# Last group's tail: part of the bias addition moved from TensorE to VectorE, and the first transposes, residual add and statistics started inside the last LSTM unit

A Trainium2 kernel in raw Bass, reviewed for correctness before it was run.

## The reference

~~~python
import numpy as np
import jax
import jax.numpy as jnp
def _softmax(x, axis=-1):
    return jax.nn.softmax(x, axis=axis)
def _gelu(x):
    return jax.nn.gelu(x, approximate=True)
def _silu(x):
    return jax.nn.silu(x)
def _sigmoid(x):
    return jax.nn.sigmoid(x)
def _layernorm(x, axis=-1, eps=1e-05):
    m = jnp.mean(x, axis=axis, keepdims=True)
    v = jnp.var(x, axis=axis, keepdims=True)
    return (x - m) / jnp.sqrt(v + eps)
def _scatter_add(tgt, idx, src, axis=0):
    return tgt.at[idx].add(src)
def _segment_sum(src, seg, n):
    return jax.ops.segment_sum(src, seg, n)
kernel_name = 'mk_adj_preln_d2_adj_r2_b007f1'
def setup_inputs(seed: int=0):
    np.random.seed(seed)
    _w = jnp.asarray
    def _rec_inputs():
        import jax
        import jax.numpy as jnp
        _gk = jax.random.key(seed)
        x = -0.000125 + 0.9999 * jax.random.normal(jax.random.fold_in(_gk, 1), (64, 128, 128), jnp.float32)
        _w = (1.0 + jnp.arange(128, dtype=jnp.float32)) ** (-0.5)
        _w = _w / _w.mean()
        _pij = jnp.clip(0.125 * _w[:, None] * _w[None, :], 0.0, 1.0)
        _a = jax.random.uniform(jax.random.fold_in(_gk, 2), (128, 128)) < _pij
        _a = jnp.logical_or(_a, jnp.swapaxes(_a, -1, -2))
        _a = jnp.logical_or(_a, jnp.eye(128, dtype=bool))
        _af = _a.astype(jnp.float32)
        _af = _af * jax.random.uniform(jax.random.fold_in(_gk, 3), (128, 128), jnp.float32, 0.05, 0.000488281)
        adj = _af
        return (x, adj)
    x, adj = _rec_inputs()
    def _L0_gnn_setup():
        import jax, jax.numpy as jnp
        import numpy as np
        B, T, D, H = (64, 1024, 128, 128)
        MAX_SKIP = 4
        def _lstm_last(Wih, Whh, bih, bhh, xs):
            N, _, Hd = xs.shape
            bias = bih + bhh
            def step(carry, x_t):
                h, c = carry
                g = x_t @ Wih.T + h @ Whh.T + bias
                i, f, gg, o = jnp.split(g, 4, axis=-1)
                c = jax.nn.sigmoid(f) * c + jax.nn.sigmoid(i) * jnp.tanh(gg)
                h = jax.nn.sigmoid(o) * jnp.tanh(c)
                return ((h, c), None)
            init = (jnp.zeros((N, Hd), xs.dtype), jnp.zeros((N, Hd), xs.dtype))
            (h_last, _), _ = jax.lax.scan(step, init, jnp.swapaxes(xs, 0, 1))
            return h_last
        key = jax.random.key(seed)
        ks = jax.random.split(key, 8)
        s = 0.05
        x = jax.random.normal(ks[0], (B, T, D), jnp.float32)
        adj = jax.random.uniform(ks[1], (T, T), jnp.float32) / T
        Wg0 = jax.random.normal(ks[2], (D, H), jnp.float32) * s
        bg0 = jnp.zeros((H,), jnp.float32)
        Wg1 = jax.random.normal(ks[3], (H, H), jnp.float32) * s
        bg1 = jnp.zeros((H,), jnp.float32)
        Wih = jax.random.normal(ks[4], (MAX_SKIP, 4 * H, H), jnp.float32) * s
        Whh = jax.random.normal(ks[5], (MAX_SKIP, 4 * H, H), jnp.float32) * s
        bih = jax.random.normal(ks[6], (MAX_SKIP, 4 * H), jnp.float32) * s
        bhh = jax.random.normal(ks[7], (MAX_SKIP, 4 * H), jnp.float32) * s
        return dict(x=x, adj=adj, Wg0=Wg0, bg0=bg0, Wg1=Wg1, bg1=bg1, Wih=Wih, Whh=Whh, bih=bih, bhh=bhh)
    _L0_gnn_all = _L0_gnn_setup()
    _L0_gnn_in = {k: v for k, v in _L0_gnn_all.items() if k in ('Wg0', 'bg0', 'Wg1', 'bg1', 'Wih', 'Whh', 'bih', 'bhh')}
    del _L0_gnn_all
    def _L1_gnn_setup():
        import jax, jax.numpy as jnp
        import numpy as np
        B, J, F_IN, F_OUT = (8192, 17, 128, 128)
        key = jax.random.key(seed)
        k1, k2, k3, k4 = jax.random.split(key, 4)
        gain = 1.414
        bound = gain * np.sqrt(6.0 / (F_IN + F_OUT))
        W = jax.random.uniform(k2, (3, F_IN, F_OUT), dtype=jnp.float32, minval=-bound, maxval=bound)
        stdv = 1.0 / np.sqrt(F_OUT)
        bias = jax.random.uniform(k4, (F_OUT,), dtype=jnp.float32, minval=-stdv, maxval=stdv)
        return {'x': jax.random.normal(k1, (B, J, F_IN), dtype=jnp.float32), 'W': W, 'adj': jax.random.uniform(k3, (J, J), dtype=jnp.float32), 'bias': bias}
    _L1_gnn_all = _L1_gnn_setup()
    _L1_gnn_in = {k: v for k, v in _L1_gnn_all.items() if k in ('W', 'bias')}
    del _L1_gnn_all
    return {'x': x, 'adj': adj, 'L0_gnn_Wg0': _L0_gnn_in['Wg0'], 'L0_gnn_bg0': _L0_gnn_in['bg0'], 'L0_gnn_Wg1': _L0_gnn_in['Wg1'], 'L0_gnn_bg1': _L0_gnn_in['bg1'], 'L0_gnn_Wih': _L0_gnn_in['Wih'], 'L0_gnn_Whh': _L0_gnn_in['Whh'], 'L0_gnn_bih': _L0_gnn_in['bih'], 'L0_gnn_bhh': _L0_gnn_in['bhh'], 'L1_gnn_W': _L1_gnn_in['W'], 'L1_gnn_bias': _L1_gnn_in['bias']}
def reference(x, adj, L0_gnn_Wg0, L0_gnn_bg0, L0_gnn_Wg1, L0_gnn_bg1, L0_gnn_Wih, L0_gnn_Whh, L0_gnn_bih, L0_gnn_bhh, L1_gnn_W, L1_gnn_bias):
    import jax
    import jax.numpy as jnp
    def _L0_gnn_ref(x, adj, Wg0, bg0, Wg1, bg1, Wih, Whh, bih, bhh):
        import jax, jax.numpy as jnp
        import numpy as np
        B, T, D, H = (64, 1024, 128, 128)
        MAX_SKIP = 4
        def _lstm_last(Wih, Whh, bih, bhh, xs):
            N, _, Hd = xs.shape
            bias = bih + bhh
            def step(carry, x_t):
                h, c = carry
                g = x_t @ Wih.T + h @ Whh.T + bias
                i, f, gg, o = jnp.split(g, 4, axis=-1)
                c = jax.nn.sigmoid(f) * c + jax.nn.sigmoid(i) * jnp.tanh(gg)
                h = jax.nn.sigmoid(o) * jnp.tanh(c)
                return ((h, c), None)
            init = (jnp.zeros((N, Hd), xs.dtype), jnp.zeros((N, Hd), xs.dtype))
            (h_last, _), _ = jax.lax.scan(step, init, jnp.swapaxes(xs, 0, 1))
            return h_last
        h = jax.nn.relu(jnp.einsum('ts,bsh->bth', adj, x @ Wg0 + bg0))
        h = jax.nn.relu(jnp.einsum('ts,bsh->bth', adj, h @ Wg1 + bg1))
        Bv, Tv, Hd = h.shape
        for p in range(1, MAX_SKIP + 1):
            nw = Tv // p
            wins = h[:, :nw * p, :].reshape(Bv * nw, p, Hd)
            last = _lstm_last(Wih[p - 1], Whh[p - 1], bih[p - 1], bhh[p - 1], wins)
            idx = jnp.arange(nw) * p + (p - 1)
            h = h.at[:, idx, :].set(last.reshape(Bv, nw, Hd))
        return h
    def _L1_gnn_ref(x, W, adj, bias):
        import jax, jax.numpy as jnp
        import numpy as np
        B, J, F_IN, F_OUT = (8192, 17, 128, 128)
        adj_0 = jnp.diag(jnp.diagonal(adj))
        adj_1 = jnp.triu(adj, k=1)
        adj_2 = jnp.tril(adj, k=-1)
        h = jnp.einsum('bjf,kfo->kbjo', x, W)
        out = jnp.einsum('ij,bjo->bio', adj_0, h[0]) + jnp.einsum('ij,bjo->bio', adj_1, h[1]) + jnp.einsum('ij,bjo->bio', adj_2, h[2])
        return out + bias[None, None, :]
    h = jnp.maximum(_layernorm(x, axis=-1), 0.0)
    x = x + _L0_gnn_ref(h, adj, L0_gnn_Wg0, L0_gnn_bg0, L0_gnn_Wg1, L0_gnn_bg1, L0_gnn_Wih, L0_gnn_Whh, L0_gnn_bih, L0_gnn_bhh)
    h = jnp.maximum(_layernorm(x, axis=-1), 0.0)
    x = x + _L1_gnn_ref(h, L1_gnn_W, adj, L1_gnn_bias)
    return x
_drawn_inputs = setup_inputs
def setup_inputs(seed=0):
    import zlib
    import numpy as np
    out = dict(_drawn_inputs(seed))
    spreads = {'L0_gnn_bg0': (0.0, 0.8), 'L0_gnn_bg1': (0.0, 0.8)}
    factors = {'L0_gnn_Wg0': 6.16,
     'L0_gnn_Wg1': 3.951,
     'L0_gnn_Wih': 2.943,
     'L0_gnn_Whh': 8.0,
     'L0_gnn_bih': 3.232,
     'L0_gnn_bhh': 3.281}
    for name, (base, spread) in spreads.items():
        noise = np.random.default_rng([zlib.crc32(name.encode()), seed]).standard_normal(out[name].shape)
        drawn = base * np.exp(spread * noise) if base else spread * noise
        out[name] = jnp.asarray(drawn.astype(out[name].dtype))
    for name, factor in factors.items():
        out[name] = (out[name] * factor).astype(out[name].dtype)
    return out
~~~

## The kernel before

This version passed the check below.

Parts that the change does not touch are left out, as marked.

~~~python
from collections import namedtuple
from contextlib import ExitStack
import concourse.bass as bass
from concourse import mybir
F32 = mybir.dt.float32
F32R = mybir.dt.float32r
ALU = mybir.AluOpType
ACT = mybir.ActivationFunctionType
B, T, D = 64, 128, 128
G = 16
GROUPS = B // G
HB = G // 2
STREAMS = 2
PACK = 512 // T
QUARTERS = 4
HBANKS = HB // PACK
EPS = 1e-5
PARTS = 3
SIDES = 2
QUADS = G // PACK
I, F, C, O = range(4)
FIRST_STEP = (I, C, O)
LATER_STEP = (I, C, F, O)
F_READ = LATER_STEP.index(F) + 1
SKIPS = (1, 2, 3, 4)
def lstm_units():
    units = []
    for p in SKIPS:
        chunks = max(1, (T // p) * HB // 512)
        nw = (T // p) // chunks
        for c in range(chunks):
            for j in range(p):
                for s in range(STREAMS):
                    units.append((p, s, j, c * nw, nw, FIRST_STEP if j == 0 else LATER_STEP))
    return units
UNITS = lstm_units()
GATES_BEFORE = [sum(len(u[5]) for u in UNITS[:k]) for k in range(len(UNITS) + 1)]
GATES = GATES_BEFORE[-1]
def ends_last_skip(k):
    p, s, j = UNITS[k][:3]
    return p == SKIPS[-1] and j == p - 1
STEPS_OF = [2 if u[5] == FIRST_STEP else 3 if ends_last_skip(k) else 4 for k, u in enumerate(UNITS)]
STEPS_BEFORE = [sum(STEPS_OF[:k]) for k in range(len(UNITS) + 1)]
STEPS = STEPS_BEFORE[-1]
def last_unit(k, s):
    return next((n for n in range(k - 1, -1, -1) if UNITS[n][1] == s), None)
LAST_OF = [last_unit(len(UNITS), s) for s in range(STREAMS)]
LOWS = len(UNITS) - STREAMS
WARM = 16
TURN, VALUE, SUM, FORGET = "turn", "value", "sum", "forget"
Piece = namedtuple("Piece", ["what", "n", "s", "after"])
Plan = namedtuple("Plan", [
    "at",
    "f_after",
    "quads",
    "between",
    "mid",
    "late",
])
FILL = {4: 6, 9: 6, 15: 5}
LOW, OWN, ADD, CENTRE, SHIFT = "low", "own", "add", "centre", "shift"
LAST = QUADS - 1
ON_SCALAR = QUADS // 2
START = {(1, 1): (Piece(TURN, 0, 1, None),), (1, 3): (Piece(SUM, -1, 0, None),),
# ... lines 65 to 72 left out
         (13, 3): (Piece(TURN, 3, 0, (FORGET, 12)),), (14, 3): (Piece(SUM, 2, 1, (FORGET, 13)),)}
START_F = {6: (SUM, 0), 7: (VALUE, 6), 10: (VALUE, 8), 11: (VALUE, 9), 12: (VALUE, 10), 13: (VALUE, 11)}
START_BETWEEN = {0: ((LOW, 0),), 1: ((ADD, -1),), 14: ((ADD, 2),)}
START_MID = {0: ((OWN, -1),), 4: ((LOW, 1),), 5: ((ADD, 0),), 7: ((OWN, 1),), 8: ((LOW, 2),),
             9: ((ADD, 1),), 12: ((OWN, 2),), 13: ((LOW, 3),)}
START_LATE = {4: ((OWN, 0),), 5: ((CENTRE, 2), (SHIFT, 0)), 6: ((SHIFT, 1), (SHIFT, 2))}
STEADY = Plan(
    at={**START, (15, 1): (Piece(VALUE, 12, 0, (TURN, 3)),), (16, 3): (Piece(VALUE, 13, 1, (SUM, 2)),),
        (17, 3): (Piece(VALUE, 14, 0, (FORGET, 16)),), (18, 3): (Piece(VALUE, 15, 1, (FORGET, 17)),)},
    f_after={**START_F, 16: (VALUE, 12), 17: (VALUE, 13), 18: (VALUE, 14), 19: (VALUE, 15)},
    quads=QUADS, between=START_BETWEEN, mid=START_MID, late={**START_LATE, 9: ((CENTRE, 3), (SHIFT, 3))})
LATE = Plan(at=START, f_after={**START_F, 16: (TURN, 3), 17: (SUM, 2)}, quads=LAST,
            between=START_BETWEEN, mid=START_MID, late={**START_LATE, 9: ((CENTRE, 3),)})
PLANS = (None,) + (GROUPS - 2) * (STEADY,) + (LATE,)
def shifted(g, q):
    return QUADS * g + q < QUADS * (GROUPS - 2) + LAST
def present(g, n):
    return g > 0 or n >= 0
POOL_SKIPS = 3
LATE_HIGH_AT = {6: ("wi",), 7: ("wh",), 16: ("wl",), 17: ("bias",)}
LATE_LOW_AT = {7: ("wi",), 9: ("wh",), 18: ("wl", "bias")}
LATE_ROW_AT = 20
LATE_ORDER = ("wi", "wh", "wl", "bias")
CELL_EARLY = (1, 2, 15)
LN_STATS_AT = {3: range(0, 3), 5: range(3, 5), 6: range(5, 9), 10: range(9, 12), 11: range(12, G)}
LN_COMBINE_AT = 11
LN_APPLY_AT = {12: (0, 1), 16: (2, 3, 4), 17: (5, 6, 7), 18: (8, 9, 10), 19: (11, 12, 13), 20: (14, 15)}
FIRST_STATS_AT = {4 + k: range(3 * k, min(3 * k + 3, G)) for k in range(6)}
FIRST_COMBINE_AT = 10
FIRST_APPLY_AT = {12 + k: (2 * k, 2 * k + 1) for k in range(G // 2)}
LN_RELU_AT = {18: 0, 20: 1}
def program(nc, x_tbd, adj_t, adj_diag, wg0, bg0_col, wg1, bg1, wih_t, whh_t, bih_t, bhh_t, w_l1, bias, out_tbd):
    with ExitStack() as ctx:
        def sb(name, shape, dt=F32):
            return ctx.enter_context(nc.sbuf_tensor(name, shape, dt))
        def sem(name):
            return ctx.enter_context(nc.semaphore(name))
        X = sb("X", [T, B, D])
        H0 = sb("H0", [T, G, D])
        H3 = sb("H3", [T, G, D])
        HTH = sb("HTH", [128, 2, PACK * T], F32R)
        HTL = sb("HTL", [128, 2, PACK * T], F32R)
        U = sb("U", [128, STREAMS, HB * T])
        Z = sb("Z", [128, STREAMS, HB * T])
        Y = sb("Y", [T, STREAMS, HB * D])
        HH = sb("HH", [128, STREAMS, T, HB], F32R)
        HL = sb("HL", [128, STREAMS, T, HB], F32R)
        HF = sb("HF", [128, STREAMS, HB // 2, T, 2])
        SH = sb("SH", [128, STREAMS, 512], F32R)
        SL = sb("SL", [128, STREAMS, 512], F32R)
        GT = sb("GT", [128, STREAMS, 4, 512])
        CS = sb("CS", [128, STREAMS, 512])
        IC = sb("IC", [128, STREAMS, 512])
        TC = sb("TC", [128, STREAMS, 512])
        HT = sb("HT", [128, STREAMS, 512])
        WI = sb("WI", [D, 4, 4 * D])
        WH = sb("WH", [D, 3, 4 * D])
        WIH = sb("WIH", [D, 4, 4 * D], F32R)
        WIL = sb("WIL", [D, 4, 4 * D], F32R)
        WHH = sb("WHH", [D, 3, 4 * D], F32R)
        WHL = sb("WHL", [D, 3, 4 * D], F32R)
        ADJ = sb("ADJ", [T, T])
        ADJ2 = sb("ADJ2", [T, SIDES, T])
        DIAG = sb("DIAG", [T, 1])
# ... lines 137 to 139 left out
        WLH = sb("WLH", [D, PARTS, D], F32R)
        WLL = sb("WLL", [D, PARTS, D], F32R)
# ... lines 142 to 144 left out
        BIAS = sb("BIAS", [T, D])
        BIASH = sb("BIASH", [T, D], F32R)
        BIAS2 = sb("BIAS2", [T, D], F32R)
        TWO = sb("TWO", [T, T], F32R)
        BI = sb("BI", [D, 16])
        BH = sb("BH", [D, 16])
        BG = sb("BG", [D, 16])
        ONES = sb("ONES", [T, D])
        IDENT = sb("IDENT", [128, 128])
# ... lines 154 to 160 left out
        LN = sb("LN", [T, 5, G])
        VE2 = sb("VE2", [T, G])
        RS2 = sb("RS2", [T, G])
        NHALF = sb("NHALF", [T, G])
        PS = ctx.enter_context(nc.psum_tensor("PS", [128, 8, 512], F32))
# ... lines 166 to 221 left out
        COMBINE = 5
# ... lines 223 to 226 left out
        def windows(h, s, p, j, w0, nw):
            first = p * w0 + j
            return h[:, s, first:first + p * (nw - 1) + 1:p, :]
        def full_windows(s, p, j, w0, nw):
            first = p * w0 + j
            return HF[:, s, :, first:first + p * (nw - 1) + 1:p, :].rearrange("p c w e -> p w c e")
        def as_pairs(ap):
            return ap.rearrange("p w (c e) -> p w c e", e=2)
        def late_parts(what):
            if what == "wi":
                return WI[:, POOL_SKIPS, :], WIH[:, POOL_SKIPS, :], WIL[:, POOL_SKIPS, :]
            if what == "wh":
                return WH[:, POOL_SKIPS - 1, :], WHH[:, POOL_SKIPS - 1, :], WHL[:, POOL_SKIPS - 1, :]
            if what == "wl":
                return WL1[:, :, :], WLH[:, :, :], WLL[:, :, :]
            return BIAS[:, :], BIASH[:, :], BIAS2[:, :]
        def values(q):
            return (WI, WH)[q % 2]
        def quad(q):
            return slice(q * PACK, (q + 1) * PACK)
        def wait_apart(eng, sem, count, met, met_count):
            count = count if isinstance(count, int) else eng.snap(count)
            eng.wait_ge(met, met_count)
            eng.wait_ge(sem, count)
        block = ctx.enter_context(nc.Block())
        @block.sync
        def _(sp):
            for q in range(QUARTERS):
                part = slice(q * G // QUARTERS, (q + 1) * G // QUARTERS)
                sp.dma_start(X[:, part, :], x_tbd[:, part, :]).then_inc(x_quarter[q], 16)
                if q == 0:
                    sp.dma_start(ADJ[:, :], adj_t).then_inc(w_adj, 16)
            sp.dma_start(WG0[:, :], wg0).then_inc(w_gcn, 16)
            sp.dma_start(BG0[:, :], bg0_col).then_inc(w_gcn, 16)
            sp.dma_start(WG1[:, :], wg1).then_inc(w_gcn, 16)
            sp.dma_start(BG1[:, :], bg1.rearrange("(a n) -> a n", a=1).broadcast_to([T, D])).then_inc(w_gcn, 16)
            sp.dma_start(BI[:, :], bih_t).then_inc(w_gcn, 16)
            sp.dma_start(BH[:, :], bhh_t).then_inc(w_gcn, 16)
            sp.dma_start(WI[:, :, :], wih_t).then_inc(w_ih, 16)
            sp.dma_start(WH[:, :, :], whh_t).then_inc(w_hh, 16)
            sp.dma_start(WL1[:, :, :], w_l1).then_inc(w_late, 16)
            sp.dma_start(DIAG[:, :], adj_diag).then_inc(w_late, 16)
            sp.dma_start(BIAS[:, :], bias.rearrange("(a n) -> a n", a=1).broadcast_to([T, D])).then_inc(w_late, 16)
            for g in range(1, GROUPS):
                sp.dma_start(X[:, g * G:(g + 1) * G, :], x_tbd[:, g * G:(g + 1) * G, :]).then_inc(x_rest, 16)
            def store(i):
                for q in range(QUADS):
                    halves = ((0, PACK // 2), (PACK // 2, PACK)) if i == GROUPS - 1 and q == LAST else ((0, PACK),)
                    for n, (lo, hi) in enumerate(halves):
                        if shifted(i, q):
                            sp.wait_ge(shifted_x, QUADS * i + q + 1)
                        sp.wait_ge(out_ready, QUADS * i + q + 1 + n)
                        part = slice(i * G + q * PACK + lo, i * G + q * PACK + hi)
                        sp.dma_start(out_tbd[:, part, :], X[:, part, :]).then_inc(stored, 16)
            for i in range(GROUPS):
                store(i)
            sp.wait_ge(stored, 16 * (GROUPS * QUADS + 1))
        @block.gpsimd
        def _(pool):
            pool.memset(ONES[:, :], 1.0).then_inc(consts, 1)
            pool.memset(NHALF[:, :], -0.5).then_inc(consts, 1)
            pool.memset(IDENT[:, :], 0.0).then_inc(consts, 1)
            pool.wait_ge(consts, 3)
# ... lines 290 to 334 left out
        def _(pe):
            def graph_u(s, g, batches=range(HB)):
                first = isinstance(g, int) and g == 0
                if not first:
# ... lines 339 to 373 left out
            def unit(k, i, plan):
                p, s, j, w0, nw, gates = UNITS[k]
                prev = last_unit(k, s)
                n = nw * HB
                if prev is None:
                    pe.wait_ge(h_high, 2 * HBANKS * i + HBANKS * (s + 1))
                    pe.wait_ge(h_low, 2 * HBANKS * i + HBANKS * s + 1)
                if s == 0 and j == 0 and w0 == 0 and isinstance(i, int) and i == 0:
                    if p <= POOL_SKIPS:
                        pe.wait_ge(split_w, 4 * p - 2)
                    else:
                        pe.wait_ge(late_low, 2)
                x_high, x_low = windows(HH, s, p, j, w0, nw), windows(HL, s, p, j, w0, nw)
                if isinstance(i, int) and i == 0 and k in FILL:
                    for n_fill in range(FILL[k]):
                        pe.matmul(bank(0, F)[:, 0:T], ONES[:, :], ONES[:, :], start=True, stop=True)
                for m, q in enumerate(gates):
                    for piece in plan.at.get((k, m), ()) if plan else ():
                        last_piece(piece, i - 1)
                    if plan and q == F and k in plan.f_after:
                        wait_read(plan.f_after[k], i - 1)
                    if j == 0 and p > 1 and m == 0:
                        pe.wait_ge(lstm_step, STEPS * i + STEPS_BEFORE[prev] + STEPS_OF[prev] - (1 if plan is None else 0))
                    if prev is not None:
                        read = UNITS[prev][5].index(q) if q in UNITS[prev][5] else 0
                        pe.wait_ge(gate_act, GATES * i + GATES_BEFORE[prev] + read + 1)
                    dst = bank(s, q)[:, 0:n].rearrange("p (w b) -> p w b", b=HB)
                    cols = slice(q * D, q * D + D)
                    pe.matmul(dst, WIH[:, p - 1, cols], x_high, start=True, stop=False)
                    pe.matmul(dst, WIL[:, p - 1, cols], x_high, start=False, stop=False)
                    if j == 0 and p > 1 and plan is None:
                        continue
                    if prev is None and m == 0:
                        pe.wait_ge(h_low, 2 * HBANKS * i + HBANKS * (s + 1))
                    if j == 0 and p > 1 and m == 0:
                        pe.wait_ge(h_out, LOWS * i + prev + 1)
                    mm = pe.matmul(dst, WIH[:, p - 1, cols], x_low, start=False, stop=(j == 0))
                    if j == 0:
                        mm.then_inc(gate_mm, 1)
                if j == 0 and p > 1 and plan is None:
                    pe.wait_ge(h_out, LOWS * i + prev + 1)
                    for q in gates:
                        pe.matmul(bank(s, q)[:, 0:n].rearrange("p (w b) -> p w b", b=HB),
                                  WIH[:, p - 1, q * D:q * D + D], x_low, start=False, stop=True).then_inc(gate_mm, 1)
                if j > 0:
                    pe.wait_ge(lstm_step, STEPS * i + STEPS_BEFORE[prev] + STEPS_OF[prev])
                    for q in gates:
                        dst = bank(s, q)[:, 0:n]
                        cols = slice(q * D, q * D + D)
                        pe.matmul(dst, WHH[:, p - 2, cols], SH[:, s, 0:n], start=False, stop=False)
                        pe.matmul(dst, WHL[:, p - 2, cols], SH[:, s, 0:n], start=False, stop=False)
                        if q == gates[0]:
                            pe.wait_ge(h_out, LOWS * i + prev + 1)
                        pe.matmul(dst, WHH[:, p - 2, cols], SL[:, s, 0:n], start=False,
                                  stop=True).then_inc(gate_mm, 1)
                for piece in plan.at.get((k, len(gates)), ()) if plan else ():
                    last_piece(piece, i - 1)
            def transpose_h(s, i):
                pe.wait_ge(lstm_step, STEPS * i + STEPS_BEFORE[LAST_OF[s] + 1])
                for n in range(HB):
                    mm = pe.transpose(as_batches(bank(s, n // PACK))[:, n % PACK, :],
                                      HF[:, s, n // 2, :, n % 2], IDENT[:, :])
                    if n % PACK == PACK - 1:
                        mm.then_inc(t_mm, 1)
            def last_turn(g, q, ps):
                if g == GROUPS - 1:
                    pe.wait_ge(centred, ON_SCALAR * g + q + 1)
                elif q < ON_SCALAR:
                    pe.wait_ge(turned_up, ON_SCALAR * g + q + 1)
                else:
                    pe.wait_ge(centred, ON_SCALAR * g + q - ON_SCALAR + 1)
                for n in range(PACK):
                    mm = pe.transpose(as_batches(ps)[:, n, :], H3[:, q * PACK + n, :], IDENT[:, :])
                mm.then_inc(turn_mm, 1)
            def last_value(g, n, ps):
                q, b = divmod(n, PACK)
                if b == 0:
                    pe.wait_ge(turn_low, QUADS * g + q + 1)
                dst = ps[:, 0:PARTS * D]
                high, low = (h[:, q % 2, b * T:b * T + T] for h in (HTH, HTL))
# ... lines 454 to 457 left out
            def last_side(g, q, k, ps, lo=0, hi=PACK):
# ... lines 459 to 463 left out
                mm = pe.matmul(ps[:, lo * D:hi * D], ADJ2[:, k, :], values(q)[:, 1 + k, lo * D:hi * D],
                               start=(k == 0 and shifted(g, q)), stop=(k == SIDES - 1))
                if k == SIDES - 1:
                    mm.then_inc(out_mm, 1)
# ... lines 468 to 470 left out
            def wait_read(after, g):
                what, n = after
                if what == TURN:
                    pe.wait_ge(turn_low, QUADS * g + n + 1)
                elif what == VALUE:
                    pe.wait_ge(value_sb, G * g + n + 1)
                elif what == SUM:
                    pe.wait_ge(out_ready, QUADS * g + n + 1)
                else:
                    pe.wait_ge(gate_act, GATES * g + GATES + GATES_BEFORE[n] + F_READ)
            def last_piece(piece, g):
                what, n, s, after = piece
# ... lines 483 to 488 left out
                elif what == VALUE:
                    last_value(g, n, bank(s, F))
                else:
                    last_sum(g, n, bank(s, F))
            pe.wait_ge(consts, 1)
# ... lines 494 to 508 left out
            def units(i, plan):
                for k in range(len(UNITS)):
                    unit(k, i, plan)
            def next_graph(i):
                pe.wait_ge(gate_act, GATES * i + GATES_BEFORE[LAST_OF[0]] + len(LATER_STEP))
                graph_u(0, i + 1)
                transpose_h(0, i)
                pe.wait_ge(gate_act, GATES * i + GATES)
                graph_u(1, i + 1)
                transpose_h(1, i)
# ... lines 519 to 524 left out
            units(0, None)
            pe.wait_ge(consts, 4)
            next_graph(0)
            pe.wait_ge(consts, 6)
            pe.wait_ge(w_late, 48)
            pe.wait_ge(late_low, len(LATE_ORDER))
            pe.wait_ge(bias_parts, 3)
            for i in range(1, GROUPS - 1):
                units(i, PLANS[i])
                next_graph(i)
            i = GROUPS - 1
            units(i, LATE)
            pe.wait_ge(gate_act, GATES * i + GATES_BEFORE[LAST_OF[0]] + len(LATER_STEP))
            transpose_h(0, i)
            last_value(i - 1, 12, bank(0, 2))
            last_value(i - 1, 13, bank(0, 3))
            pe.wait_ge(gate_act, GATES * i + GATES)
            last_value(i - 1, 14, bank(1, 2))
            last_value(i - 1, 15, bank(1, 3))
            transpose_h(1, i)
            wait_read((VALUE, 12), i - 1)
            last_side(i - 1, LAST, 0, bank(0, 2))
            def tail_turn(q):
                if q < 2:
                    pe.wait_ge(x2_ready, 2 * HBANKS * i + q + 1)
                else:
                    wait_read((TURN, q - 2), i)
                last_turn(i, q, bank(0, q % 2))
            def tail_values(q):
                for n in range(q * PACK, q * PACK + PACK):
                    if n < 3:
                        wait_read((VALUE, 13 + n), i - 1)
                    else:
                        wait_read((VALUE, n - 3), i)
                    last_value(i, n, (bank(0, 3), bank(1, 2), bank(1, 3))[n % 3])
            def tail_sum(q):
                if q < 2:
                    pe.wait_ge(x2_ready, 2 * HBANKS * i + HBANKS + q + 1)
                else:
                    wait_read((SUM, q - 2), i)
                last_sum(i, q, bank(1, q % 2))
            tail_turn(0)
            last_side(i - 1, LAST, 1, bank(0, 2))
            tail_values(0)
            tail_turn(1)
# ... lines 570 to 577 left out
            wait_read((SUM, 1), i)
            last_sum(i, LAST, bank(1, 1), 0, PACK // 2)
            wait_read((SUM, -1), i)
            last_sum(i, LAST, bank(0, 2), PACK // 2, PACK)
        @block.scalar
        def _(act):
# ... lines 584 to 610 left out
            def late_bias_row():
                act.wait_ge(late_high, len(LATE_ORDER))
                act.wait_ge(late_low, len(LATE_ORDER))
                act.activation(BIAS2[0:1, :], BIASH[0:1, :].bitcast(F32), ACT.Copy).then_inc(bias_parts, 1)
            def turn_up(g, q, ps):
                act.wait_ge(turn_mm, QUADS * g + q + 1)
                act.activation(HTH[:, q % 2, :], ps, ACT.Relu).then_inc(turn_high, 1)
            def copy_value(g, n, ps):
                q, b = divmod(n, PACK)
                if b == 0 and QUADS * g + q >= 2:
                    act.wait_ge(own_ready, QUADS * g + q - 1)
                if g == GROUPS - 1 and b == 0:
                    act.wait_ge(rs2, STREAMS * g + q + 1)
# ... lines 624 to 653 left out
            def unit(k, i, plan):
# ... lines 655 to 665 left out
                for m, q in enumerate(gates):
                    for piece in plan.at.get((k, m), ()) if plan and j == 0 else ():
                        last_copy(piece, i - 1)
                    act.wait_ge(gate_mm, GATES * i + GATES_BEFORE[k] + m + 1)
                    act.activation(GT[:, s, q, 0:n], bank(s, q)[:, 0:n],
                                   ACT.Tanh if q == C else ACT.Sigmoid,
                                   bias=BG[:, 4 * (p - 1) + q:4 * (p - 1) + q + 1]).then_inc(gate_act, 1)
                for piece in plan.at.get((k, len(gates)), ()) if plan else ():
                    last_copy(piece, i - 1)
                act.wait_ge(cell_ready, len(UNITS) * i + k + 1)
                act.activation(TC[:, s, 0:n], CS[:, s, 0:n], ACT.Tanh).then_inc(tanh_ready, 1)
            def units(i, more, plan):
# ... lines 678 to 711 left out
        def _(dve):
            def stats1(g, batches):
                for b in batches:
                    dve.bn_stats(ST1[:, b, :], X[:, g * G + b, :]).then_inc(bn1, 1)
            def combine(st, done, count, before, minus, ve, var, lo, hi):
# ... lines 717 to 729 left out
                dve.tensor_scalar(ve[:, lo:hi], both, 1 / D, EPS, ALU.mult, ALU.add).then_inc(var, 1)
            def norm_h0(g, ready, batches):
                dve.wait_ge(rs1, ready)
                for b in batches:
                    dve.tensor_scalar(H0[:, b, :], X[:, g * G + b, :], MINUS1[:, b:b + 1], RS1[:, b:b + 1],
                                      ALU.add, ALU.mult).then_inc(norm1, 1)
# ... lines 736 to 755 left out
            def unit_cell(k, i):
                p, s, j, w0, nw, gates = UNITS[k]
                n = nw * HB
                done = GATES * i + GATES_BEFORE[k]
                steps = STEPS * i + STEPS_BEFORE[k]
                dve.wait_ge(gate_act, done + 2)
                if j == 0:
                    dve.tensor_tensor(CS[:, s, 0:n], GT[:, s, I, 0:n], GT[:, s, C, 0:n],
                                      ALU.mult).then_inc(cell_ready, 1)
                    return
                dve.tensor_tensor(IC[:, s, 0:n], GT[:, s, I, 0:n], GT[:, s, C, 0:n],
                                  ALU.mult).then_inc(lstm_step, 1)
                dve.wait_ge(gate_act, done + 3)
                dve.tensor_tensor(CS[:, s, 0:n], GT[:, s, F, 0:n], CS[:, s, 0:n],
                                  ALU.mult).then_inc(lstm_step, 1)
                dve.wait_ge(lstm_step, steps + 2)
                dve.tensor_tensor(CS[:, s, 0:n], IC[:, s, 0:n], CS[:, s, 0:n],
                                  ALU.add).then_inc(cell_ready, 1)
            def hidden_parts(k):
                p, s, j, w0, nw, gates = UNITS[k]
                n = nw * HB
                if j == p - 1:
                    return (as_pairs(windows(HH, s, p, j, w0, nw)), as_pairs(windows(HL, s, p, j, w0, nw)),
                            full_windows(s, p, j, w0, nw))
                return SH[:, s, 0:n], SL[:, s, 0:n], HT[:, s, 0:n]
            def unit_hidden(k, i, direct):
                p, s, j, w0, nw, gates = UNITS[k]
                n = nw * HB
                steps = STEPS * i + STEPS_BEFORE[k] + STEPS_OF[k]
                high, low, full = hidden_parts(k)
                dve.wait_ge(tanh_ready, len(UNITS) * i + k + 1)
                o, tc = GT[:, s, O, 0:n], TC[:, s, 0:n]
                if j == p - 1:
                    o, tc = (as_pairs(a.rearrange("p (w b) -> p w b", b=HB)) for a in (o, tc))
                if direct and j == p - 1 and p != SKIPS[-1]:
                    dve.tensor_tensor(high, o, tc, ALU.mult).then_inc(lstm_step, 1)
                    dve.tensor_tensor(full, o, tc, ALU.mult).then_inc(lstm_step, 1)
                    return
                dve.tensor_tensor(full, o, tc, ALU.mult).then_inc(lstm_step, 1)
                if ends_last_skip(k):
                    return
                dve.wait_ge(lstm_step, steps - 1)
                dve.tensor_copy(high, full).then_inc(lstm_step, 1)
            def unit_low(k, i):
                if ends_last_skip(k):
                    return
                high, low, full = hidden_parts(k)
                dve.wait_ge(lstm_step, STEPS * i + STEPS_BEFORE[k] + STEPS_OF[k])
                dve.tensor_tensor(low, full, high.bitcast(F32), ALU.subtract).then_inc(h_out, 1)
            def add_x(s, i, banks=range(HBANKS)):
                for n in banks:
                    dve.wait_ge(t_mm, 2 * HBANKS * i + s * HBANKS + n + 1)
# ... lines 808 to 817 left out
            def combine_quad(q):
                i = GROUPS - 1
                combine(ST2, bn2, G * i + PACK * (q + 1), COMBINE * (QUARTERS + 3 * i + q),
                        MINUS2, VE2, var2, q * PACK, q * PACK + PACK)
            def stats_quad(q):
                i = GROUPS - 1
                wait_apart(dve, x2_ready, 2 * HBANKS * i + q + 1, x_quarter[0], 16)
                for b in range(q * PACK, q * PACK + PACK):
                    dve.bn_stats(ST2[:, b, :], X[:, i * G + b, :]).then_inc(bn2, 1)
            def centre(g, q):
                if g == GROUPS - 1:
                    wait_apart(dve, var2, 2 * STREAMS * g + 2 * q + 2, x_quarter[0], 16)
                elif q % 2 == 0:
                    wait_apart(dve, var2, 2 * STREAMS * g + q + 2, x_quarter[0], 16)
                part = bass.ds(g * G + q * PACK, PACK)
                dve.tensor_tensor(H3[:, quad(q), :], X[:, part, :],
                                  MINUS2[:, quad(q)].unsqueeze(2).broadcast_to([T, PACK, D]),
                                  ALU.add).then_inc(centred, 1)
            def turn_down(g, q, ps):
                dve.wait_ge(turn_high, QUADS * g + q + 1)
                dve.scalar_tensor_tensor(out=HTL[:, q % 2, :], in0=ps, scalar=0.0,
                                         in1=HTH[:, q % 2, :].bitcast(F32),
                                         op0=ALU.max, op1=ALU.subtract).then_inc(turn_low, 1)
            def add_bias(g, q):
                if q < ON_SCALAR:
                    dve.wait_ge(turned_up, ON_SCALAR * g + q + 1)
                part = slice(g * G + q * PACK, g * G + (q + 1) * PACK)
                dve.tensor_tensor(X[:, part, :], X[:, part, :], BIAS[:, :].unsqueeze(1).broadcast_to([T, PACK, D]),
                                  ALU.add).then_inc(shifted_x, 1)
            def add_own(g, q):
                dve.wait_ge(value_sb, G * g + q * PACK + PACK)
                part = bass.ds(g * G + q * PACK, PACK)
                dve.scalar_tensor_tensor(out=X[:, part, :], in0=as_batches(values(q)[:, 0, :]), scalar=DIAG[:, 0:1],
                                         in1=X[:, part, :], op0=ALU.mult, op1=ALU.add).then_inc(own_ready, 1)
            def add_out(g, q, ps, lo=0, hi=PACK):
                if lo == 0:
                    wait_apart(dve, own_ready, QUADS * g + q + 1, x_quarter[0], 16)
                dve.wait_ge(out_mm, QUADS * g + q + (1 if lo == 0 else 2))
                part = slice(g * G + q * PACK + lo, g * G + q * PACK + hi)
                dve.tensor_tensor(X[:, part, :], as_batches(ps)[:, lo:hi, :], X[:, part, :],
# ... lines 858 to 882 left out
            low_h(1, 0)
            dve.wait_ge(x_rest, 16 * (GROUPS - 1))
            def home(plan, what, n):
                return next(bank(p.s, F) for ps in plan.at.values() for p in ps if (p.what, p.n) == (what, n))
            def last_step(what, g, q, plan):
                if not present(g, q):
                    return
                if what == CENTRE:
                    centre(g, q)
                elif what == SHIFT:
                    add_bias(g, q)
                elif what == LOW:
                    turn_down(g, q, home(plan, TURN, q))
                elif what == OWN:
                    add_own(g, q)
                else:
                    add_out(g, q, home(plan, SUM, q))
            def units(i, more, plan):
                for k in range(len(UNITS)):
                    if k not in CELL_EARLY:
                        unit_cell(k, i)
                    for what, q in plan.mid.get(k, ()) if plan else ():
                        last_step(what, i - 1, q, plan)
                    stats_at, combine_at, apply_at = (
                        (LN_STATS_AT, LN_COMBINE_AT, LN_APPLY_AT) if plan else
                        (FIRST_STATS_AT, FIRST_COMBINE_AT, FIRST_APPLY_AT))
                    if more and k in stats_at:
                        stats1(i + 1, stats_at[k])
                    if more and k == combine_at:
                        combine(ST1, bn1, G * i + 2 * G, COMBINE * (QUARTERS + 3 * i),
                                MINUS1, VE1, var1, 0, G)
                    if more and k in apply_at:
                        norm_h0(i + 1, QUARTERS + i + 1, apply_at[k])
                    unit_hidden(k, i, plan is None)
                    for what, q in plan.between.get(k, ()) if plan else ():
                        last_step(what, i - 1, q, plan)
                    if k + 1 in CELL_EARLY:
                        unit_cell(k + 1, i)
                    unit_low(k, i)
                    for what in LATE_LOW_AT.get(k, ()) if plan is None else ():
                        late_split_low(what)
                    for what, q in plan.late.get(k, ()) if plan else ():
                        last_step(what, i - 1, q, plan)
            def next_graph(i):
                add_x(0, i)
                stats2(0, i)
                add_x(1, i)
                bias_z(0, i + 1)
                combine2(0, i)
# ... lines 932 to 934 left out
                stats2(1, i)
                low_h(0, i + 1)
                combine2(1, i)
                low_h(1, i + 1)
            units(0, True, None)
            next_graph(0)
            for i in range(1, GROUPS - 1):
                units(i, True, PLANS[i])
                next_graph(i)
            i = GROUPS - 1
            units(i, False, LATE)
            for q in range(2):
                add_x(0, i, range(q, q + 1))
                stats_quad(q)
                if q == 1:
                    turn_down(i, 0, bank(0, 0))
                combine_quad(q)
                centre(i, q)
            add_x(1, i, range(1))
            add_own(i - 1, LAST)
            add_x(1, i, range(1, HBANKS))
            turn_down(i, 1, bank(0, 1))
            stats_quad(2)
            combine_quad(2)
            centre(i, 2)
            add_own(i, 0)
            stats_quad(3)
            turn_down(i, 2, bank(0, 0))
            combine_quad(3)
            centre(i, 3)
            add_out(i - 1, LAST, bank(0, 2))
            add_out(i, 0, bank(1, 0))
            add_own(i, 1)
            turn_down(i, 3, bank(0, 1))
            add_out(i, 1, bank(1, 1))
            add_own(i, 2)
            add_out(i, 2, bank(1, 0))
            add_own(i, LAST)
            add_out(i, LAST, bank(1, 1), 0, PACK // 2)
            add_out(i, LAST, bank(0, 2), PACK // 2, PACK)
def kernel(**inputs):
    import numpy as np
    import concourse.bacc as bacc
    from concourse import mybir as _mybir
    from concourse.bass_utils import run_bass_kernel_spmd
    a = {k: np.asarray(v) for k, v in inputs.items()}
    def gates_t(w):
        return w.transpose(2, 0, 1)
    laid_out = {
        "x_tbd": a["x"].transpose(1, 0, 2),
# ... lines 985 to 999 left out
    for name, v in laid_out.items():
        v = np.ascontiguousarray(v)
        arrays[name] = v
        args.append(nc.dram_tensor(name, v.shape, _mybir.dt.from_np(v.dtype), kind="ExternalInput").ap())
    args.append(nc.dram_tensor("out_tbd", (T, B, D), _mybir.dt.float32, kind="ExternalOutput").ap())
    program(nc, *args)
    r = run_bass_kernel_spmd(nc, [arrays], core_ids=[0])
    return np.ascontiguousarray(r.results[0]["out_tbd"].transpose(1, 0, 2))
~~~

## The change

The change shortens the end of the kernel. In the last group, half of stream 0's transposes are issued inside the last LSTM unit of stream 1, ahead of its last O-gate matmuls (those with `WHH` and `WHL`). VectorE then adds that quad into `X` and takes its layer-norm statistics while it would otherwise wait for gates and tanh. The output bias of quad 3 of group 2 and of quads 2 and 3 of the last group is added to `X` on VectorE by `add_bias`, so TensorE no longer runs bias matmuls for them, and the store waits follow through `shifts_to`.

~~~diff
--- before.py
+++ after.py
@@ -81,12 +81,14 @@
         (17, 3): (Piece(VALUE, 14, 0, (FORGET, 16)),), (18, 3): (Piece(VALUE, 15, 1, (FORGET, 17)),)},
     f_after={**START_F, 16: (VALUE, 12), 17: (VALUE, 13), 18: (VALUE, 14), 19: (VALUE, 15)},
     quads=QUADS, between=START_BETWEEN, mid=START_MID, late={**START_LATE, 9: ((CENTRE, 3), (SHIFT, 3))})
 LATE = Plan(at=START, f_after={**START_F, 16: (TURN, 3), 17: (SUM, 2)}, quads=LAST,
-            between=START_BETWEEN, mid=START_MID, late={**START_LATE, 9: ((CENTRE, 3),)})
+            between=START_BETWEEN, mid=START_MID, late={**START_LATE, 9: ((CENTRE, 3), (SHIFT, 3))})
 PLANS = (None,) + (GROUPS - 2) * (STEADY,) + (LATE,)
 def shifted(g, q):
-    return QUADS * g + q < QUADS * (GROUPS - 2) + LAST
+    return g < GROUPS - 1 or q >= ON_SCALAR
+def shifts_to(g, q):
+    return QUADS * g + q + 1 - (ON_SCALAR if g == GROUPS - 1 else 0)
 def present(g, n):
     return g > 0 or n >= 0
 POOL_SKIPS = 3
 LATE_HIGH_AT = {6: ("wi",), 7: ("wh",), 16: ("wl",), 17: ("bias",)}
@@ -273,9 +275,9 @@
                 for q in range(QUADS):
                     halves = ((0, PACK // 2), (PACK // 2, PACK)) if i == GROUPS - 1 and q == LAST else ((0, PACK),)
                     for n, (lo, hi) in enumerate(halves):
                         if shifted(i, q):
-                            sp.wait_ge(shifted_x, QUADS * i + q + 1)
+                            sp.wait_ge(shifted_x, shifts_to(i, q))
                         sp.wait_ge(out_ready, QUADS * i + q + 1 + n)
                         part = slice(i * G + q * PACK + lo, i * G + q * PACK + hi)
                         sp.dma_start(out_tbd[:, part, :], X[:, part, :]).then_inc(stored, 16)
             for i in range(GROUPS):
@@ -417,8 +419,11 @@
                                   WIH[:, p - 1, q * D:q * D + D], x_low, start=False, stop=True).then_inc(gate_mm, 1)
                 if j > 0:
                     pe.wait_ge(lstm_step, STEPS * i + STEPS_BEFORE[prev] + STEPS_OF[prev])
                     for q in gates:
+                        if i == GROUPS - 1 and k == LAST_OF[1] and q == gates[-1]:
+                            pe.wait_ge(gate_act, GATES * i + GATES_BEFORE[LAST_OF[0]] + len(LATER_STEP))
+                            transpose_h(0, i, range(PACK))
                         dst = bank(s, q)[:, 0:n]
                         cols = slice(q * D, q * D + D)
                         pe.matmul(dst, WHH[:, p - 2, cols], SH[:, s, 0:n], start=False, stop=False)
                         pe.matmul(dst, WHL[:, p - 2, cols], SH[:, s, 0:n], start=False, stop=False)
@@ -427,11 +432,11 @@
                         pe.matmul(dst, WHH[:, p - 2, cols], SL[:, s, 0:n], start=False,
                                   stop=True).then_inc(gate_mm, 1)
                 for piece in plan.at.get((k, len(gates)), ()) if plan else ():
                     last_piece(piece, i - 1)
-            def transpose_h(s, i):
+            def transpose_h(s, i, batches=range(HB)):
                 pe.wait_ge(lstm_step, STEPS * i + STEPS_BEFORE[LAST_OF[s] + 1])
-                for n in range(HB):
+                for n in batches:
                     mm = pe.transpose(as_batches(bank(s, n // PACK))[:, n % PACK, :],
                                       HF[:, s, n // 2, :, n % 2], IDENT[:, :])
                     if n % PACK == PACK - 1:
                         mm.then_inc(t_mm, 1)
@@ -533,10 +538,9 @@
                 units(i, PLANS[i])
                 next_graph(i)
             i = GROUPS - 1
             units(i, LATE)
-            pe.wait_ge(gate_act, GATES * i + GATES_BEFORE[LAST_OF[0]] + len(LATER_STEP))
-            transpose_h(0, i)
+            transpose_h(0, i, range(PACK, HB))
             last_value(i - 1, 12, bank(0, 2))
             last_value(i - 1, 13, bank(0, 3))
             pe.wait_ge(gate_act, GATES * i + GATES)
             last_value(i - 1, 14, bank(1, 2))
@@ -764,8 +768,10 @@
                                       ALU.mult).then_inc(cell_ready, 1)
                     return
                 dve.tensor_tensor(IC[:, s, 0:n], GT[:, s, I, 0:n], GT[:, s, C, 0:n],
                                   ALU.mult).then_inc(lstm_step, 1)
+                if i == GROUPS - 1 and k == LAST_OF[1]:
+                    add_x(0, i, range(1))
                 dve.wait_ge(gate_act, done + 3)
                 dve.tensor_tensor(CS[:, s, 0:n], GT[:, s, F, 0:n], CS[:, s, 0:n],
                                   ALU.mult).then_inc(lstm_step, 1)
                 dve.wait_ge(lstm_step, steps + 2)
@@ -838,9 +844,9 @@
                 dve.scalar_tensor_tensor(out=HTL[:, q % 2, :], in0=ps, scalar=0.0,
                                          in1=HTH[:, q % 2, :].bitcast(F32),
                                          op0=ALU.max, op1=ALU.subtract).then_inc(turn_low, 1)
             def add_bias(g, q):
-                if q < ON_SCALAR:
+                if q < ON_SCALAR and g < GROUPS - 1:
                     dve.wait_ge(turned_up, ON_SCALAR * g + q + 1)
                 part = slice(g * G + q * PACK, g * G + (q + 1) * PACK)
                 dve.tensor_tensor(X[:, part, :], X[:, part, :], BIAS[:, :].unsqueeze(1).broadcast_to([T, PACK, D]),
                                   ALU.add).then_inc(shifted_x, 1)
@@ -912,8 +918,10 @@
                         combine(ST1, bn1, G * i + 2 * G, COMBINE * (QUARTERS + 3 * i),
                                 MINUS1, VE1, var1, 0, G)
                     if more and k in apply_at:
                         norm_h0(i + 1, QUARTERS + i + 1, apply_at[k])
+                    if i == GROUPS - 1 and k == LAST_OF[1]:
+                        stats_quad(0)
                     unit_hidden(k, i, plan is None)
                     for what, q in plan.between.get(k, ()) if plan else ():
                         last_step(what, i - 1, q, plan)
                     if k + 1 in CELL_EARLY:
@@ -943,11 +951,11 @@
                 next_graph(i)
             i = GROUPS - 1
             units(i, False, LATE)
             for q in range(2):
-                add_x(0, i, range(q, q + 1))
-                stats_quad(q)
                 if q == 1:
+                    add_x(0, i, range(q, q + 1))
+                    stats_quad(q)
                     turn_down(i, 0, bank(0, 0))
                 combine_quad(q)
                 centre(i, q)
             add_x(1, i, range(1))
@@ -964,12 +972,14 @@
             centre(i, 3)
             add_out(i - 1, LAST, bank(0, 2))
             add_out(i, 0, bank(1, 0))
             add_own(i, 1)
+            add_bias(i, 2)
             turn_down(i, 3, bank(0, 1))
             add_out(i, 1, bank(1, 1))
             add_own(i, 2)
             add_out(i, 2, bank(1, 0))
+            add_bias(i, LAST)
             add_own(i, LAST)
             add_out(i, LAST, bank(1, 1), 0, PACK // 2)
             add_out(i, LAST, bank(0, 2), PACK // 2, PACK)
 def kernel(**inputs):
~~~

## The check

The check is the build for the chip, then a run in the instruction-level simulator with its race detector on. The run must end, and the outputs must be finite and agree with the reference within bounds. The ways it can end:

A. it passes
B. a data race: two accesses to the same memory (SBUF, PSUM or DRAM) that nothing orders, a PSUM bank conflict among them
C. a semaphore race: a wait that different increments can meet, or an increment or clear that is not ordered with a wait and can change what the wait sees
D. deadlock or hang: instructions wait on each other for ever, whether the build finds the cycle, the simulator stops, or the run times out
E. NaN or inf turns up in an output or on the way
F. wrong values: finite, but they differ from the reference by more than the check allows
G. a read of memory that was never written or still holds another tile's data, or an access out of bounds
H. the build refuses the kernel: no space, an operand or instruction that the hardware rules do not allow, or a check of the builder such as low-precision accumulation
I. the chip stops the program with an error

## The review, before the run

The numbers used are 22 units, `LAST_OF` = (20, 21), `GROUPS` = 4, `QUADS` = 4, `ON_SCALAR` = 2 and last group i = 3.

**Early transposes (PE, unit 21).** They write `bank(0, 0)`. The wait on `GATES_BEFORE[LAST_OF[0]] + len(LATER_STEP)` means ScalarE has read all four banks of unit 20. `transpose_h` waits for `STEPS_BEFORE[21]`, which is the end of unit 20's `HF` write. Neither wait depends on unit 21's O gate, so there is no cycle. The open O accumulation is in `bank(1, O)`, a different bank. The remaining four transposes go to `bank(0, 1)` after the same gate wait in program order. Safe.

**`t_mm` and `x2_ready`.** `t_mm` still climbs 13, 14, 15, 16. `add_x(0, i, range(1))` waits for 13. PE reaches those transposes after the I, C and F matmuls, and the DVE has already passed unit 20, so it can proceed. `stats_quad(0)` waits for `x2_ready` 13. `bn2` reaches 52 before `combine_quad(0)` needs it. `tail_turn(0)` reuses `bank(0, 0)` only after `x2_ready` 13. Safe.

**`lstm_step` and `gate_mm`.** Neither the inserted transposes nor `add_x` increments them. Safe.

**`shifted_x`.** Groups 0 to 2 now give 12 increments in quad order, and the tail gives 13 and 14. `shifts_to(3, 2)` = 13 and `shifts_to(3, 3)` = 14. `shifts_to(2, 3)` = 12 is met by the new `(SHIFT, 3)` at unit 9. Stores also wait for `out_ready`. Safe.

**PE bias.** With `shifted` true, `start=(k == 0 and shifted(g, q))` makes the first side matmul open the group. Each affected quad therefore gets its bias exactly once. The bias matmul itself is in omitted lines, but the earlier quads already used both forms. Shapes, dtypes and fp32 addition order raise no concern.

**Layer-norm input.** `centre(i, 2)` and `centre(i, 3)` read `X` before `add_bias` changes it. In the last group ScalarE does not centre, so dropping the `turned_up` wait for g = 3 is harmless.

**`X` between `add_bias` and `add_own` in the tail (least trusted).** The code is `add_bias(i, LAST)` followed immediately by `add_own(i, LAST)`. The first writes `X[:, 60:64, :]` and increments `shifted_x` to 14. The second reads the same bytes as `in1=X[:, part, :]`. Its only wait is `dve.wait_ge(value_sb, G * g + q * PACK + PACK)`, that is 64.

`value_sb` comes from ScalarE copies of PE results. Those depend on `turn_low` 16, `own_ready` and `rs2`, all produced without this `add_bias`. Only SP ever waits for `shifted_x` in the code shown. No semaphore edge says that the bias write has finished.

The Trainium skill's VectorE page states that consecutive instructions on this engine do not make a read-after-write safe, and that the tail of the earlier output can be read stale.

The rest of the kernel respects this. `unit_cell` waits for `lstm_step` `steps + 2` before the add, `unit_hidden` waits for `steps - 1` before the copy, and `add_out` waits for `own_ready` after `add_own`.

In the steady plan, SHIFT before OWN is also covered. Between SHIFT 1 (late 6) and OWN 1 (mid 7), `unit_cell(7)` waits on a later VectorE increment. The tail has no such wait.

`add_bias(i, 2)` to `add_own(i, 2)` is weaker in the same way. Only `turn_down(i, 3)` and `add_out(i, 1)` stand between. Their waits are `turn_high` 16, `own_ready` 14 (from the earlier `add_own(i, 1)`) and `out_mm` 14. These need not follow the bias write, depending on the omitted PE order.

Simulated values would probably be right, because instructions execute in order. A detector that tracks same-engine pipelining should report the unordered write and read. It passes only if same-engine pairs are exempt.

Chances: A 0.19, B 0.73, C 0.02, D 0.02, E 0.005, F 0.015, G 0.01, H 0.01, I 0.00.

Forecast: B

## The result

The version failed with a data race.

~~~text
RaceCondition: Single-core race (core 0)
READ(X) without proper synchronization with prior op WRITE(X) which is DVE instruction #864, but this READ is only synchronized with DVE instructions through #863.
Prior Instruction I-5796 : DVE TensorTensor out=[dt.float32@X_set+7168:[[8192, 128], [1, 512]]] in=[dt.float32@X_set+7168:[[8192, 128], [1, 512]], dt.float32@BIAS_set:[[128, 128], [0, 4], [1, 128]]] op=AluOpType.add  update:S[shifted_x]++1
Current Instruction I-5804 : DVE TensorScalarPtr wait:S[value_sb]>=60 out=[dt.float32@X_set+7168:[[8192, 128], [1, 512]]] in=[dt.float32@WI_set:[[2048, 128], [1, 512]], dt.float32@DIAG_set:[[1, 128], [1, 1]], dt.float32@X_set+7168:[[8192, 128], [1, 512]]] op0=AluOpType.mult reverse0=False op1=AluOpType.add reverse1=False apply_transpose=False is_tensor_scalar_addr=False is_scalar_tensor_tensor=True is_tensor_tensor_scan=False negate_second_output=False  update:S[own_ready]++1
~~~

## The repair

A later version passed the same check. Against the failing version:

~~~diff
--- before.py
+++ after.py
@@ -846,18 +846,20 @@
                                          op0=ALU.max, op1=ALU.subtract).then_inc(turn_low, 1)
             def add_bias(g, q):
                 if q < ON_SCALAR and g < GROUPS - 1:
                     dve.wait_ge(turned_up, ON_SCALAR * g + q + 1)
                 part = slice(g * G + q * PACK, g * G + (q + 1) * PACK)
                 dve.tensor_tensor(X[:, part, :], X[:, part, :], BIAS[:, :].unsqueeze(1).broadcast_to([T, PACK, D]),
                                   ALU.add).then_inc(shifted_x, 1)
             def add_own(g, q):
                 dve.wait_ge(value_sb, G * g + q * PACK + PACK)
+                if g == GROUPS - 1 and shifted(g, q):
+                    dve.wait_ge(shifted_x, shifts_to(g, q))
                 part = bass.ds(g * G + q * PACK, PACK)
                 dve.scalar_tensor_tensor(out=X[:, part, :], in0=as_batches(values(q)[:, 0, :]), scalar=DIAG[:, 0:1],
                                          in1=X[:, part, :], op0=ALU.mult, op1=ALU.add).then_inc(own_ready, 1)
             def add_out(g, q, ps, lo=0, hi=PACK):
                 if lo == 0:
                     wait_apart(dve, own_ready, QUADS * g + q + 1, x_quarter[0], 16)
                 dve.wait_ge(out_mm, QUADS * g + q + (1 if lo == 0 else 2))
                 part = slice(g * G + q * PACK + lo, g * G + q * PACK + hi)
                 dve.tensor_tensor(X[:, part, :], as_batches(ps)[:, lo:hi, :], X[:, part, :],
~~~

## Why

The fault is a same-engine read after write on `X` in the last group's tail. The changed tail runs these VectorE steps in this order:

- `add_own(i, 1)`
- `add_bias(i, 2)`
- `turn_down(i, 3, bank(0, 1))`
- `add_out(i, 1, bank(1, 1))`
- `add_own(i, 2)`

The tool's addresses name the quad. `X` holds 64 * 128 = 8192 elements per partition, and 7168 / 128 = 56. With i = 3, quad 2 starts at batch 48 + 8 = 56. The reading instruction waits for `value_sb` 60 = 16 * 3 + 2 * 4 + 4 and reads `WI`, which is `values(2)`. The prior one increments `shifted_x` and reads `BIAS`. The pair is `add_bias(i, 2)` and `add_own(i, 2)`.

The phrase "through #863" can be worked out as well. `add_bias` is the DVE instruction right after `add_own(i, 1)`, which raises `own_ready` to 14. `add_out(i, 1)` waits for `own_ready` 4 * 3 + 1 + 1 = 14. That wait covers `add_own(i, 1)` and everything before it, and stops one instruction short of the bias write, #864.

The other waits in between do not help. `turn_down(i, 3)` waits for `turn_high`. `value_sb` 60 needs `turn_low` 15 and `own_ready` 13 in the lines printed. The only VectorE increments made after the bias write's own and before `add_own(i, 2)` are `turn_low` 16 and `out_ready` 14. The verdict shows that no wait reached by `add_own(i, 2)` carried them back. In the code shown, `shifted_x` itself was awaited only by the stores.

The version before had no such pair. Its `shifted` was false for the whole last group, so the tail contained no `add_bias`.

The repair's two added lines in `add_own` close it:

- `if g == GROUPS - 1 and shifted(g, q):` selects quads 2 and 3 of the last group.
- `dve.wait_ge(shifted_x, shifts_to(g, q))` waits for 13 and 14, which are the counts those two `add_bias` calls produce after the 12 of groups 0 to 2.

This is a real ordering on the writer's completion. It cannot block for ever, because both increments come from instructions earlier in the same queue.

`add_bias(i, LAST)` followed at once by `add_own(i, LAST)` has the same gap. The failing run stopped at quad 2, so it never reported quad 3. The repair covers both quads and the later version passed. No run with a repair of quad 2 alone is shown.

The early transposes, the moved `add_x` and `stats_quad`, the new `(SHIFT, 3)`, the `turned_up` guard and the store's `shifts_to` play no part in the message. They are unchanged in the version that passed.

## On a chip

The hazard is a real one: the Trainium skill's VectorE page says that program order and the drain between operations do not make a same-engine read after write safe. For the reported pair harm is doubtful, since that page found one intervening VectorE operation enough in its cases and two stand here; the adjacent quad 3 pair has none, and a stale read there would drop the bias from some elements. The page measured scalar operands and a read of a tile's tail, not a read of a whole 512-element range from its start, so nothing shown settles whether wrong values would appear.

## The review in hindsight

The forecast was right. The deciding step was to ask what `add_own` waits for. The review found only `value_sb`, and noted that "Only SP ever waits for `shifted_x` in the code shown." Comparing this with `unit_cell`, `unit_hidden` and `add_out`, which all wait on VectorE's own increments, turned the suspicion into a forecast.

It put quad 3 first because the two calls are adjacent, and called quad 2 "weaker in the same way". The tool reported quad 2, which comes earlier in the queue; the report does not rank the two pairs. The review already held the number that explains the message: `own_ready` 14 comes "from the earlier `add_own(i, 1)`", so it ends one instruction before the bias write.

One sentence is only partly worked out: "In the steady plan, SHIFT before OWN is also covered." It worked through quad 1 only. For quad 0 the plan runs OWN at unit 4 and SHIFT at unit 5, the opposite order, which the review did not discuss. That did not affect the result.

## What to carry to other kernels

When work moves from one engine to another, list every later access to the bytes it now writes, those on the new engine included, and find the wait that covers each one. In this check, VectorE operations standing between a write and a read on that engine ordered nothing by themselves: where no explicit drain stands between them, work out which instruction each wait's count comes from, and check that it is the write or a later compute instruction in the same VectorE queue, or comes from another engine that had already waited for one of these. An increment that only a store waits for does not protect the next compute step on the same data, unless that step waits for the store's completion.
